# Attention scores regrouped into one full-depth and one half-depth product, with a shared raw buffer and re-timed q/k/v steps

A Trainium2 kernel in raw Bass, reviewed for correctness before it was run.

## The reference

~~~python
import numpy as np
import jax
import jax.numpy as jnp
def _softmax(x, axis=-1):
    return jax.nn.softmax(x, axis=axis)
def _gelu(x):
    return jax.nn.gelu(x, approximate=True)
def _silu(x):
    return jax.nn.silu(x)
def _sigmoid(x):
    return jax.nn.sigmoid(x)
def _layernorm(x, axis=-1, eps=1e-05):
    m = jnp.mean(x, axis=axis, keepdims=True)
    v = jnp.var(x, axis=axis, keepdims=True)
    return (x - m) / jnp.sqrt(v + eps)
def _scatter_add(tgt, idx, src, axis=0):
    return tgt.at[idx].add(src)
def _segment_sum(src, seg, n):
    return jax.ops.segment_sum(src, seg, n)
kernel_name = 'mk_sandwich_d1_jaxref_r4_185ccd'
def setup_inputs(seed: int=0):
    np.random.seed(seed)
    _w = jnp.asarray
    def _L0_attn_setup():
        import jax, jax.numpy as jnp
        import numpy as np
        EMBED = 1024
        HEADS = 16
        HEAD_DIM = EMBED // HEADS
        ROT = 64
        B, S = (1, 512)
        MASK_VAL = -1000000000.0
        def _rotate_every_two(x):
            r = jnp.stack((x[..., 1::2], x[..., ::2]), axis=-1)
            return r.reshape(x.shape)
        def _fixed_pos_embedding(seq_len, rot_dim):
            inv_freq = 1.0 / 10000.0 ** (jnp.arange(0, rot_dim, 2, dtype=jnp.float32) / rot_dim)
            t = jnp.arange(seq_len, dtype=jnp.float32)
            sinusoid = jnp.einsum('i,j->ij', t, inv_freq)
            return (jnp.sin(sinusoid), jnp.cos(sinusoid))
        def _apply_rotary(x, sin, cos):
            sin = jnp.repeat(sin[None, :, None, :], 2, axis=3)
            cos = jnp.repeat(cos[None, :, None, :], 2, axis=3)
            return x * cos + _rotate_every_two(x) * sin
        key = jax.random.key(seed)
        ks = jax.random.split(key, 5)
        sc = 0.02
        return {'hidden_states': jax.random.normal(ks[0], (B, S, EMBED), jnp.float32), 'Wq': jax.random.normal(ks[1], (EMBED, EMBED), jnp.float32) * sc, 'Wk': jax.random.normal(ks[2], (EMBED, EMBED), jnp.float32) * sc, 'Wv': jax.random.normal(ks[3], (EMBED, EMBED), jnp.float32) * sc, 'Wo': jax.random.normal(ks[4], (EMBED, EMBED), jnp.float32) * sc}
    _L0_attn_in = _L0_attn_setup()
    def _L0_ffn_setup():
        import jax, jax.numpy as jnp
        import numpy as np
        ALPHA = 32
        R = 16
        SCALING = ALPHA / R
        key = jax.random.key(seed)
        k1, k2, k3, k4 = jax.random.split(key, 4)
        B_, S, D = (4, 512, 1024)
        H, r, O = (8, R, 1024)
        x = jax.random.normal(k1, (B_, S, D), dtype=jnp.float32)
        A = jax.random.normal(k2, (H, r, D), dtype=jnp.float32) * 0.02
        Bm = jax.random.normal(k3, (H, O, r), dtype=jnp.float32) * 0.02
        Wr = jax.random.normal(k4, (H, D), dtype=jnp.float32) * 0.02
        br = jnp.zeros((H,), dtype=jnp.float32)
        return {'x': x, 'A': A, 'B': Bm, 'Wr': Wr, 'br': br}
    _L0_ffn_in = _L0_ffn_setup()
    _d = {'L0_attn_hidden_states': _L0_attn_in['hidden_states'], 'L0_attn_Wq': _L0_attn_in['Wq'], 'L0_attn_Wk': _L0_attn_in['Wk'], 'L0_attn_Wv': _L0_attn_in['Wv'], 'L0_attn_Wo': _L0_attn_in['Wo'], 'L0_ffn_A': _L0_ffn_in['A'], 'L0_ffn_B': _L0_ffn_in['B'], 'L0_ffn_Wr': _L0_ffn_in['Wr'], 'L0_ffn_br': _L0_ffn_in['br']}
    _x0 = _d['L0_attn_hidden_states']
    _d['L0_attn_hidden_states'] = jax.random.normal(jax.random.fold_in(jax.random.key(seed), 1), (4, 512, 1024), dtype=_x0.dtype)
    del _x0
    return _d
def reference(L0_attn_hidden_states, L0_attn_Wq, L0_attn_Wk, L0_attn_Wv, L0_attn_Wo, L0_ffn_A, L0_ffn_B, L0_ffn_Wr, L0_ffn_br):
    def _L0_attn_ref(hidden_states, Wq, Wk, Wv, Wo):
        import jax, jax.numpy as jnp
        import numpy as np
        EMBED = 1024
        HEADS = 16
        HEAD_DIM = EMBED // HEADS
        ROT = 64
        B, S = (1, 512)
        MASK_VAL = -1000000000.0
        def _rotate_every_two(x):
            r = jnp.stack((x[..., 1::2], x[..., ::2]), axis=-1)
            return r.reshape(x.shape)
        def _fixed_pos_embedding(seq_len, rot_dim):
            inv_freq = 1.0 / 10000.0 ** (jnp.arange(0, rot_dim, 2, dtype=jnp.float32) / rot_dim)
            t = jnp.arange(seq_len, dtype=jnp.float32)
            sinusoid = jnp.einsum('i,j->ij', t, inv_freq)
            return (jnp.sin(sinusoid), jnp.cos(sinusoid))
        def _apply_rotary(x, sin, cos):
            sin = jnp.repeat(sin[None, :, None, :], 2, axis=3)
            cos = jnp.repeat(cos[None, :, None, :], 2, axis=3)
            return x * cos + _rotate_every_two(x) * sin
        b, s, e = hidden_states.shape
        q = (hidden_states @ Wq).reshape(b, s, HEADS, HEAD_DIM)
        k = (hidden_states @ Wk).reshape(b, s, HEADS, HEAD_DIM)
        v = (hidden_states @ Wv).reshape(b, s, HEADS, HEAD_DIM)
        sin, cos = _fixed_pos_embedding(s, ROT)
        q = jnp.concatenate([_apply_rotary(q[..., :ROT], sin, cos), q[..., ROT:]], axis=-1)
        k = jnp.concatenate([_apply_rotary(k[..., :ROT], sin, cos), k[..., ROT:]], axis=-1)
        q = q.transpose(0, 2, 1, 3)
        k = k.transpose(0, 2, 1, 3)
        v = v.transpose(0, 2, 1, 3)
        logits = jnp.einsum('bhqd,bhkd->bhqk', q, k)
        causal = jnp.tril(jnp.ones((s, s), dtype=bool))[None, None]
        logits = jnp.where(causal, logits, MASK_VAL)
        logits = logits / jnp.sqrt(jnp.float32(HEAD_DIM))
        attn = jax.nn.softmax(logits, axis=-1)
        out = jnp.einsum('bhqk,bhkd->bhqd', attn, v)
        out = out.transpose(0, 2, 1, 3).reshape(b, s, e)
        return out @ Wo
    def _L0_ffn_ref(x, A, B, Wr, br):
        import jax, jax.numpy as jnp
        import numpy as np
        ALPHA = 32
        R = 16
        SCALING = ALPHA / R
        H = A.shape[0]
        router_logits = jnp.einsum('bsd,hd->bsh', x, Wr) + br
        scores = H * jax.nn.softmax(router_logits, axis=-1)
        low = jnp.einsum('bsd,hrd->bshr', x, A)
        out = jnp.einsum('bshr,hor,bsh->bso', low, B, scores)
        return SCALING * out
    x = L0_attn_hidden_states
    x = x + _layernorm(_L0_attn_ref(_layernorm(x, axis=-1), L0_attn_Wq, L0_attn_Wk, L0_attn_Wv, L0_attn_Wo), axis=-1)
    x = x + _layernorm(_L0_ffn_ref(_layernorm(x, axis=-1), L0_ffn_A, L0_ffn_B, L0_ffn_Wr, L0_ffn_br), axis=-1)
    return x
_drawn_inputs = setup_inputs
def setup_inputs(seed=0):
    import zlib
    import numpy as np
    out = dict(_drawn_inputs(seed))
    spreads = {'L0_ffn_br': (0.0, 0.1)}
    factors = {}
    for name, (base, spread) in spreads.items():
        noise = np.random.default_rng([zlib.crc32(name.encode()), seed]).standard_normal(out[name].shape)
        drawn = base * np.exp(spread * noise) if base else spread * noise
        out[name] = jnp.asarray(drawn.astype(out[name].dtype))
    for name, factor in factors.items():
        out[name] = (out[name] * factor).astype(out[name].dtype)
    return out
~~~

## The kernel before

This version passed the check below.

Parts that the change does not touch are left out, as marked.

~~~python
from contextlib import ExitStack
import concourse.bass as bass
from concourse import mybir
F32 = mybir.dt.float32
F32R = mybir.dt.float32r
ALU = mybir.AluOpType
ACT = mybir.ActivationFunctionType
AX = mybir.AxisListType
P = 128
EMBED = 1024
SEQ = 512
BATCHES = 4
HEADS = 16
DH = EMBED // HEADS
TOKENS = BATCHES * SEQ
KC = EMBED // P
PAIRS = HEADS // 2
QT = SEQ // P
STEPS = 2 * QT
HALVES = 2
UNITS = PAIRS * BATCHES
UPH = UNITS // HALVES
GROUP_MM = 3 * KC
MM_STEP = 3 * GROUP_MM // STEPS
TILES = TOKENS // P
EXPERTS = 8
RANK = 16
HR = EXPERTS * RANK
LOGITS = EXPERTS
WLT = 256
LN_STEPS = 5
ARW = HR + LOGITS
SCORE_SCALE = float(EXPERTS) * (32.0 / RANK)
EPS = 1e-5
MASKED = -1e30
SOFT = DH ** -0.5
CHUNKS = 8
SWAP = [p ^ 1 for p in range(32)]
def sandwich_kernel(nc, x, wqkv, wo, ar, bt, br, cos, sin, scratch, out):
    with ExitStack() as ctx:
        def sb(stack, name, shape, dt=F32):
            return stack.enter_context(nc.sbuf_tensor(name, shape, dt))
        def sem(name):
            return ctx.enter_context(nc.semaphore(name))
        bank = [ctx.enter_context(nc.psum_tensor(f"bank{i}", [P, 512], F32)) for i in range(8)]
        grp_ps = bank[0:2]
        sc_ps = bank[2:4]
        pt_ps = bank[4:6]
        o_ps = bank[6]
        tr_ps = bank[7]
        y_ps = [grp_ps, sc_ps]
        big_hi = sb(ctx, "big_hi", [P, 8192], F32R)
        big_lo = sb(ctx, "big_lo", [P, 8192], F32R)
# ... lines 54 to 63 left out
        oT = xin[:, :, :].rearrange("p i (c t) -> p i c t", c=KC)
        ident = sb(ctx, "ident", [P, P])
        stats = sb(ctx, "stats", [P, 2, 6])
        mv = sb(ctx, "mv", [P, 2])
        ve = sb(ctx, "ve", [P, 1])
        lnv = sb(ctx, "lnv", [P, 1])
        r0 = sb(ctx, "r0", [P, 1])
        rr = sb(ctx, "rr", [P, 1])
        cc = sb(ctx, "cc", [P, 1])
        rstd = sb(ctx, "rstd", [P, 1])
        nmr = sb(ctx, "nmr", [P, 1])
        sB = ExitStack()
        qk_hi = sb(sB, "qk_hi", [P, 2, 2, SEQ], F32R)
        qk_lo = sb(sB, "qk_lo", [P, 2, 2, SEQ], F32R)
        v_hl = sb(sB, "v_hl", [P, 2, QT, 2, 2 * DH], F32R)
        mask = sb(sB, "mask", [P, SEQ])
        cos_sb = sb(sB, "cos_sb", [P, SEQ])
        sin_sb = sb(sB, "sin_sb", [P, SEQ])
        raw = sb(sB, "raw", [P, SEQ])
        swapped = sb(sB, "swapped", [P, SEQ])
        rot_c = sb(sB, "rot_c", [P, SEQ])
        rot_s = sb(sB, "rot_s", [P, SEQ])
        vraw = sb(sB, "vraw", [P, SEQ])
        neg = sb(sB, "neg", [P, 2, SEQ])
        prob = sb(sB, "prob", [P, 4, SEQ])
        pT_hi = sb(sB, "pT_hi", [P, 2, QT, SEQ], F32R)
        pT_lo = sb(sB, "pT_lo", [P, 2, QT, SEQ], F32R)
        nmax = sb(sB, "nmax", [P, 4])
        rsum = sb(sB, "rsum", [P, 4])
        rinv = sb(sB, "rinv", [P, 4])
        o_low = sb(sB, "o_low", [DH, SEQ])
        o_sum = sb(sB, "o_sum", [DH, 2, SEQ])
        xn = sb(sB, "xn", [P, 2, EMBED])
        wo_raw = [w_raw[:, 0, :], w_raw[:, 1, :], w_raw[:, 2, :], xn[:, 0, :], xn[:, 1, :]]
        sB.close()
        sC = ExitStack()
        ar_hi = sb(sC, "ar_hi", [P, KC, ARW], F32R)
# ... lines 101 to 183 left out
        def late(count, first):
            return not isinstance(count, int) or count >= first
        def real(u):
            return not isinstance(u, int) or 0 <= u < UNITS
        def trailing(u, s, lag):
# ... lines 189 to 191 left out
        def x_fill(batch, c):
            v_before = {0: 0, 1: 0, 2: UPH - 2, 3: UPH - 1}[batch] + (1 if batch >= 2 and c >= 2 else 0)
            return CHUNKS * batch + c + v_before
        def v_fill(u, half):
            chunks = 2 * CHUNKS if half == 0 else 4 * CHUNKS
            if isinstance(u, int):
# ... lines 198 to 232 left out
        def _(sp):
# ... lines 234 to 248 left out
            def load_wo(c):
# ... lines 250 to 252 left out
                elif c == 3:
                    sp.wait_ge(tr_done, x_fill(3, CHUNKS - 1) + 1)
                elif c >= 5:
                    sp.wait_ge(wo_lo_done[(c - 5) % 2], (c - 5) // 2 + 1)
# ... lines 257 to 270 left out
            sp.dma_start(cos_sb[:, :], cos).then_inc(tables_in, 16)
            sp.dma_start(sin_sb[:, :], sin).then_inc(tables_in, 16)
            load_w(1, 0, 0)
            load_w(2, 0, 0)
# ... lines 275 to 309 left out
            for h in range(2):
                sp.wait_ge(o_out[h], 16 * UNITS)
            load_xres(0, 0)
            sp.dma_start(ar_raw[:, :, :], ar).then_inc(ffn_in, 16)
# ... lines 314 to 335 left out
        def _(pool):
            pool.memset(ident[:, :], 0.0).then_inc(consts, 1)
            pool.memset(mask[:, :], 0.0).then_inc(consts, 1)
            pool.wait_ge(consts, 2)
            pool.affine_select(out=ident[:, :], in_=ident[:, :], compare_op=ALU.not_equal, fill=1.0,
                               base=0, pattern=[[-1, P]], channel_multiplier=1).then_inc(consts, 1)
            diag = mask[:, SEQ - P:SEQ]
            pool.affine_select(out=diag, in_=diag, compare_op=ALU.is_ge, fill=MASKED,
                               base=0, pattern=[[-1, P]], channel_multiplier=1).then_inc(consts, 1)
            pool.wait_ge(tables_in, 32)
            def divide(u, s):
                a, q, g = trailing(u, s, 1)
                if real(a):
                    pool.wait_ge(inv_done, g + 1)
                    pool.sem_inc(gate_pool, 1)
                    p = prob[:, q % 4, 0:P * (q % QT + 1)]
                    pool.tensor_scalar(p, p, rinv[:, q % 4:q % 4 + 1], 1.0, ALU.mult, ALU.mult
                                       ).then_inc(prob_done, 1)
            def rotate(u, k):
                m = 2 * u + k
                pool.wait_ge(grp_read, 3 * u + k + 1)
                if late(m, 1):
                    pool.wait_ge(rot_done, m)
                    pool.wait_ge(qk_hi_done, m)
                    pool.wait_ge(qk_lo_done, m)
                pool.tensor_tensor(rot_c[:, :], raw[:, :], cos_sb[:, :], ALU.mult).then_inc(rot_mul, 1)
                pool.wait_ge(swap_done, m + 1)
                pool.tensor_tensor(rot_s[:, :], swapped[:, :], sin_sb[:, :], ALU.mult).then_inc(rot_mul, 1)
            def w_low(m, n):
                pool.wait_ge(w_hi_done[m], n + 1)
                pool.tensor_tensor(w_lo[:, m, :], w_raw[:, m, :], w_hi[:, m, :].bitcast(F32), ALU.subtract
                                   ).then_inc(w_lo_done[m], 1)
            for m in range(3):
                w_low(m, 0)
            def slot(pair, b, half):
                u = 2 * pair + b + UPH * half
                n = pair + PAIRS * half
                for s in range(STEPS):
                    divide(u, s)
                    if s == 2 and b == 0 and real(u) and late(n, 1):
                        w_low(2, n)
                    if s in (5, 7) and b == 1 and not (isinstance(u, int) and u >= UNITS - 1):
                        w_low(s // 7, n + 1)
                    if real(u) and s in (3, 6):
                        rotate(u, s // 6)
                    if isinstance(u, int) and u == UNITS and s % 2:
                        pool.wait_ge(wo_hi_done, s + 1)
                        pool.tensor_tensor(wo_lo[:, s, :], wo_raw[s % 5], wo_hi[:, s, :].bitcast(F32), ALU.subtract
                                           ).then_inc(wo_lo_done[1], 1)
            run_slots(pool, slot)
            def oT_low(t, i):
                pool.wait_ge(oT_hi_done, t + 1)
                pool.tensor_tensor(oT_lo[:, i, :, :], oT[:, i, :, :], oT_hi[:, i, :, :].bitcast(F32), ALU.subtract
                                   ).then_inc(oT_lo_done, 1)
            oT_low(0, 0)
            oT_low(1, 1)
            def turn(t, i):
                if tiled(t - 2):
                    pool.wait_ge(normed, ln_third(t - 2) + 1)
                    pool.tensor_tensor(res[:, i, :], res[:, i, :], x1[:, i, :], ALU.add).then_inc(res_done, 1)
                if tiled(t + 2) and not (isinstance(t, int) and t >= TILES - 2):
                    oT_low(t + 2, i)
            turn(0, 0)
            turn(1, 1)
            turn(2, 0)
            turn(3, 1)
            with pool.Fori(4, TILES - 2, 2) as t:
                turn(t, 0)
                turn(t + 1, 1)
# ... lines 405 to 407 left out
        def _(act):
# ... lines 409 to 418 left out
            def x_normal(n):
                act.wait_ge(ln_dve, LN_STEPS * (n + 1))
                if n >= 2:
                    act.wait_ge(tr_done, x_fill((n - 2) // 4, 2 * ((n - 2) % 4) + 1) + 1)
                normal(xn[:, n % 2, :], xin[:, n % 2, :]).then_inc(normed, 1)
            def x_chunk(batch, c):
                act.wait_ge(tr_done, x_fill(batch, c) + 1)
                if batch >= 2 and c == 0:
                    act.wait_ge(grp_done, 3 * (UPH - 3 + batch))
                dst = xT_hi[:, batch % 2, 4 * (c % 2):4 * (c % 2) + 4, P * (c // 2):P * (c // 2) + P]
                act.activation(dst, x_bank(batch, c)[:, :].rearrange("p (c t) -> p c t", c=4), ACT.Copy).then_inc(tr_hi, 1)
            def w_high(m, n):
                act.wait_ge(w_in[m], 16 * n + 16)
                if late(n, 1):
                    act.wait_ge(grp_done, 6 * n - 2 + m)
                act.activation(w_hi[:, m, :], w_raw[:, m, :], ACT.Copy).then_inc(w_hi_done[m], 1)
            def exponent(u, s):
                a, q, g = trailing(u, s, 1)
                if real(a):
                    n = P * (q % QT + 1)
                    act.wait_ge(neg_done, g + 1)
                    if late(g, 4):
                        act.wait_ge(t_done, g - 3)
                    act.activation(prob[:, q % 4, 0:n], neg[:, q % 2, 0:n], ACT.Exp, scale=-1.0,
                                   bias=nmax[:, q % 4:q % 4 + 1], accum_out=rsum[:, q % 4:q % 4 + 1]
                                   ).then_inc(exp_done, 1)
            def pt_high(u, s):
                a, q, g = trailing(u, s, 3)
                if real(a):
                    i, h = q % QT, q // QT
                    act.wait_ge(t_done, g + 1)
                    if late(a, 1):
                        act.wait_ge(pv_done, 2 * a + h - 1)
                    act.activation(pT_hi[:, h, 0:i + 1, P * i:P * i + P],
                                   pt_ps[q % 2][:, 0:P * (i + 1)].rearrange("p (j t) -> p j t", j=i + 1),
                                   ACT.Copy).then_inc(pt_hi_done, 1)
            def qk_raw(u, b, k):
                m = 2 * u + k
                act.wait_ge(grp_done, 3 * u + k + 1)
                if late(m, 1):
                    act.wait_ge(rot_done, m)
                act.activation(raw[:, :], grp_ps[(b + k) % 2][:, :], ACT.Copy).then_inc(grp_read, 1)
            def qk_high(u, b, k):
                act.wait_ge(rot_done, 2 * u + k + 1)
                if late(u, 2):
                    act.wait_ge(s_done, STEPS * (u - 1))
                act.activation(qk_hi[:, b, k, :], rot_c[:, :], ACT.Copy).then_inc(qk_hi_done, 1)
            def v_raw(u, b, fill):
                act.wait_ge(grp_done, 3 * u + 3)
                act.wait_ge(tr_done, fill)
                act.activation(vraw[:, :], grp_ps[b][:, :], ACT.Copy).then_inc(grp_read, 1)
            def v_high(u, b, fill):
                act.wait_ge(tr_done, fill + 1)
                if late(u, 2):
                    act.wait_ge(pv_done, 2 * (u - 1))
                act.activation(v_hl[:, b, :, :, 0:DH].rearrange("p j h d -> p (j h) d"),
                               tr_ps[:, :].rearrange("p (j d) -> p j d", d=DH), ACT.Copy).then_inc(tr_hi, 1)
            def o_lower(a, h):
                n = 2 * a + h
                act.wait_ge(pv_done, n + 1)
                if late(n, 1):
                    act.wait_ge(osum_done, n)
                act.activation(o_low[:, :], o_ps[DH:2 * DH, :], ACT.Copy).then_inc(olow_done, 1)
            def slot(pair, b, half):
                u = 2 * pair + b + UPH * half
                n = pair + PAIRS * half
                fill = v_fill(u, half)
                for s in range(STEPS):
                    batch, tiles, chunks = x_turns(u, s)
                    exponent(u, s)
                    for t in tiles:
                        ln_start(t)
                    if s == 0 and real(u - 1):
                        v_raw(u - 1, 1 - b, v_fill(u - 1, half) + 1)
                    if s == 1 and real(u - 2):
                        o_lower(u - 2, 0)
                    if s == 5 and real(u - 2):
                        o_lower(u - 2, 1)
                    if s == 2 and real(u - 1):
                        v_high(u - 1, 1 - b, fill)
                    pt_high(u, s)
                    if real(u):
                        if s == 1 and b == 0 and late(n, 1):
                            w_high(2, n)
                        if s == 3:
                            qk_raw(u, b, 0)
                        if s == 4:
                            qk_high(u, b, 0)
                        if s == 5:
                            qk_raw(u, b, 1)
                        if s == 7:
                            qk_high(u, b, 1)
                        if b == 1 and not (isinstance(u, int) and u == UNITS - 1):
                            if s == 4:
                                w_high(0, n + 1)
                            if s == 6:
                                w_high(1, n + 1)
                    for c in chunks:
                        x_chunk(batch, c)
                    for t in tiles:
                        x_normal(t)
                    if isinstance(u, int) and u == UNITS:
                        wo_high(s)
                    if isinstance(u, int) and u == UNITS + 1 and s < 2:
                        oT_high(s, s, 16)
            def wo_high(c):
                act.wait_ge(grp_done, 3 * UNITS)
                act.wait_ge(wo_in[c % 5], 16 * (c // 5 + 1))
                act.activation(wo_hi[:, c, :], wo_raw[c % 5], ACT.Copy).then_inc(wo_hi_done, 1)
            def oT_high(t, i, count):
                act.wait_ge(oT_in[i], count)
                if late(t, 2):
                    act.wait_ge(y_done, t - 1)
                act.activation(oT_hi[:, i, :, :], oT[:, i, :, :], ACT.Copy).then_inc(oT_hi_done, 1)
            act.preload_act_table_set("natural_log_exp_and_others")
            for n in range(5):
# ... lines 535 to 544 left out
            def x2T_high(t, k):
# ... lines 546 to 548 left out
                act.activation(x2T_hi[:, 4 * k:4 * k + 4, :], tr_ps[:, :].rearrange("p (c t) -> p c t", c=4),
                               ACT.Copy).then_inc(x2T_hi_done, 1)
            def turn(t, i):
                if tiled(t - 2):
# ... lines 553 to 578 left out
                if middle:
                    act.wait_ge(wlt_done, t)
                    if late(t, 2):
                        act.wait_ge(e_done, t - 1)
                    act.activation(wlT_hi[:, :], o_ps[:, WLT:WLT + P], ACT.Copy).then_inc(wlT_hi_done, 1)
                if tiled(t):
                    ln_rstd(ln_second(t))
                    normal(xn2[:, :], x1[:, i, :]).then_inc(normed, 1)
                if isinstance(t, int) and t == 0:
                    act.wait_ge(ffn_in, 48)
                    act.activation(ar_hi[:, :, :], ar_raw[:, :, :], ACT.Copy).then_inc(ffn_hi_done, 1)
                    act.activation(bt_hi[:, :], bt_raw[:, :], ACT.Copy).then_inc(ffn_hi_done, 1)
            turn(0, 0)
            turn(1, 1)
# ... lines 593 to 600 left out
        def _(dve):
# ... lines 602 to 608 left out
            def ln_variance(n):
# ... lines 610 to 612 left out
                dve.wait_ge(ln_stat, 3 * n + 3)
                dve.tensor_scalar(ve[:, :], mv[:, 1:2], EPS, None, ALU.add).then_inc(ln_dve, 1)
            def ln_scale(n):
                dve.wait_ge(ln_act, 2 * n + 2)
                dve.wait_ge(ln_dve, LN_STEPS * n + 1)
                dve.scalar_tensor_tensor(out=rr[:, :], in0=r0[:, :], scalar=ve[:, 0:1], in1=r0[:, :],
                                         op0=ALU.mult, op1=ALU.mult).then_inc(ln_dve, 1)
                dve.wait_ge(ln_dve, LN_STEPS * n + 2)
                dve.tensor_scalar(cc[:, :], rr[:, :], -0.5, 1.5, ALU.mult, ALU.add).then_inc(ln_dve, 1)
                if late(n, 1):
                    dve.wait_ge(normed, n)
                dve.wait_ge(ln_dve, LN_STEPS * n + 3)
                dve.tensor_tensor(rstd[:, :], cc[:, :], r0[:, :], ALU.mult).then_inc(ln_dve, 1)
                dve.wait_ge(ln_dve, LN_STEPS * n + 4)
                dve.scalar_tensor_tensor(out=nmr[:, :], in0=mv[:, 0:1], scalar=-1.0, in1=rstd[:, :],
                                         op0=ALU.mult, op1=ALU.mult).then_inc(ln_dve, 1)
            def x_variance(n):
                dve.wait_ge(x_in[n % 2], 16 * (n // 2 + 1))
                ln_stats([xin[:, n % 2, 0:512], xin[:, n % 2, 512:1024]])
                ln_variance(n)
            def x_chunk(batch, c):
# ... lines 634 to 636 left out
                dve.tensor_tensor(xT_lo[at], x_bank(batch, c)[:, :].rearrange("p (c t) -> p c t", c=4),
                                  xT_hi[at].bitcast(F32), ALU.subtract).then_inc(tr_lo, 1)
            def negate(u, s):
                a, q, g = trailing(u, s, 1)
                if real(a):
                    n = P * (q % QT + 1)
                    dve.wait_ge(s_done, g + 1)
                    if late(g, 2):
                        dve.wait_ge(exp_done, g - 1)
                    dve.sem_inc(gate_dve, 1)
                    dve.tensor_tensor_reduce(neg[:, q % 2, 0:n], sc_ps[q % 2][:, 0:n], mask[:, SEQ - n:SEQ],
                                             -SOFT, 3e38, ALU.add, ALU.min, nmax[:, q % 4:q % 4 + 1]
                                             ).then_inc(neg_done, 1)
            def invert(u, s):
                a, q, g = trailing(u, s, 1)
                if real(a):
                    dve.wait_ge(exp_done, g + 1)
                    if late(g, 4):
                        dve.wait_ge(prob_done, g - 3)
                    dve.reciprocal(rinv[:, q % 4:q % 4 + 1], rsum[:, q % 4:q % 4 + 1]).then_inc(inv_done, 1)
            def pt_low(u, s):
                a, q, g = trailing(u, s, 3)
                if real(a):
                    i, h = q % QT, q // QT
                    dve.wait_ge(pt_hi_done, g + 1)
                    at = (slice(None), h, slice(0, i + 1), slice(P * i, P * i + P))
                    dve.tensor_tensor(pT_lo[at], pt_ps[q % 2][:, 0:P * (i + 1)].rearrange("p (j t) -> p j t", j=i + 1),
                                      pT_hi[at].bitcast(F32), ALU.subtract).then_inc(pt_lo_done, 1)
            def swap(u, k):
                m = 2 * u + k
                dve.wait_ge(grp_read, 3 * u + k + 1)
                if late(m, 1):
                    dve.wait_ge(rot_mul, 2 * m)
                dve.sem_inc(gate_dve, 1)
                dve.stream_shuffle(swapped[:, :], raw[:, :], SWAP).then_inc(swap_done, 1)
            def rotate(u, k):
                m = 2 * u + k
                dve.wait_ge(rot_mul, 2 * m + 2)
                dve.tensor_tensor(rot_c[:, :], rot_c[:, :], rot_s[:, :], ALU.add).then_inc(rot_done, 1)
            def qk_low(u, b, k):
                dve.wait_ge(qk_hi_done, 2 * u + k + 1)
                dve.tensor_tensor(qk_lo[:, b, k, :], rot_c[:, :], qk_hi[:, b, k, :].bitcast(F32), ALU.subtract
                                  ).then_inc(qk_lo_done, 1)
            def v_low(b, fill):
                dve.wait_ge(tr_hi, fill + 1)
                dve.tensor_tensor(v_hl[:, b, :, :, DH:2 * DH].rearrange("p j h d -> p (j h) d"),
                                  tr_ps[:, :].rearrange("p (j d) -> p j d", d=DH),
                                  v_hl[:, b, :, :, 0:DH].rearrange("p j h d -> p (j h) d").bitcast(F32),
                                  ALU.subtract).then_inc(tr_lo, 1)
            def o_add(a, h):
                dve.wait_ge(olow_done, 2 * a + h + 1)
                if late(a, 1):
                    dve.wait_ge(o_out[h], 16 * a)
                dve.tensor_tensor(o_sum[:, h, :], o_ps[0:DH, :], o_low[:, :], ALU.add).then_inc(osum_done, 1)
            def slot(pair, b, half):
                u = 2 * pair + b + UPH * half
                fill = v_fill(u, half)
                for s in range(STEPS):
                    batch, tiles, chunks = x_turns(u, s)
                    negate(u, s)
                    for t in tiles:
                        x_variance(t)
                    if s == 0 and real(u - 1):
                        qk_low(u - 1, 1 - b, 1)
                    if s == 1 and real(u - 2):
                        o_add(u - 2, 0)
                    if s == 5 and real(u - 2):
                        o_add(u - 2, 1)
                    if real(u):
                        if s == 3:
                            swap(u, 0)
                        if s == 4:
                            rotate(u, 0)
                        if s == 6:
                            swap(u, 1)
                        if s == 7:
                            rotate(u, 1)
                    invert(u, s)
                    if s == 2 and real(u - 1):
                        v_low(1 - b, fill)
                    pt_low(u, s)
                    if real(u):
                        if s == 4:
                            qk_low(u, b, 0)
                    for t in tiles:
                        ln_scale(t)
                    for c in chunks:
                        x_chunk(batch, c)
                    if isinstance(u, int) and u == UNITS and s % 2 == 0:
                        dve.wait_ge(wo_hi_done, s + 1)
                        dve.tensor_tensor(wo_lo[:, s, :], wo_raw[s % 5], wo_hi[:, s, :].bitcast(F32), ALU.subtract
                                          ).then_inc(wo_lo_done[0], 1)
            dve.wait_ge(consts, 4)
            for n in range(5):
                x_variance(n)
                if n:
# ... lines 733 to 737 left out
            for h in range(2):
                dve.wait_ge(o_out[h], 16 * UNITS)
            def turn(t, i):
                middle = tiled(t - 1) and not (isinstance(t, int) and t > TILES)
                if tiled(t - 2):
                    dve.wait_ge(e_done, t - 1)
                    layernorm(ln_third(t - 2), [e[:, :] for e in pt_ps])
                if middle:
                    for k in range(2):
                        dve.wait_ge(x2T_hi_done, 2 * (t - 1) + k + 1)
                        dve.tensor_tensor(x2T_lo[:, 4 * k:4 * k + 4, :],
                                          tr_ps[:, :].rearrange("p (c t) -> p c t", c=4),
                                          x2T_hi[:, 4 * k:4 * k + 4, :].bitcast(F32), ALU.subtract
                                          ).then_inc(x2T_lo_done, 1)
                if tiled(t):
# ... lines 753 to 755 left out
                if middle:
                    m = 5 * (t - 1)
                    dve.wait_ge(low_done, t)
                    dve.tensor_tensor(logit[:, :], o_ps[:, HR:ARW], br_sb[:, :], ALU.add).then_inc(soft_dve, 1)
                    dve.wait_ge(soft_dve, m + 1)
                    dve.tensor_reduce(lmax[:, :], logit[:, :], AX.X, ALU.max, negate=True).then_inc(soft_dve, 1)
                if tiled(t):
                    ln_scale(ln_first(t))
                if middle:
# ... lines 765 to 772 left out
                    dve.tensor_tensor(wlow[:, :].rearrange("p (h r) -> p h r", h=EXPERTS),
                                      o_ps[:, 0:HR].rearrange("p (h r) -> p h r", h=EXPERTS),
                                      score[:, :].rearrange("p (h o) -> p h o", o=1).to_broadcast([P, EXPERTS, RANK]),
                                      ALU.mult).then_inc(wlow_done, 1)
                if tiled(t):
                    dve.wait_ge(normed, ln_first(t) + 1)
                    dve.wait_ge(xres_in[i], 8 * (t - i) + 16)
                    if late(t, 2):
                        dve.wait_ge(res_done, t - 1)
                    dve.tensor_tensor(x1[:, i, :], z[:, :], xres[:, i, :], ALU.add).then_inc(x1_done, 1)
                if middle:
                    dve.wait_ge(wlT_hi_done, t)
# ... lines 785 to 789 left out
                if isinstance(t, int) and t == 0:
                    dve.wait_ge(ffn_hi_done, 2)
                    dve.tensor_tensor(ar_lo[:, :, :], ar_raw[:, :, :], ar_hi[:, :, :].bitcast(F32), ALU.subtract
                                      ).then_inc(ffn_lo_done, 1)
                    dve.tensor_tensor(bt_lo[:, :], bt_raw[:, :], bt_hi[:, :].bitcast(F32), ALU.subtract
                                      ).then_inc(ffn_lo_done, 1)
            turn(0, 0)
# ... lines 797 to 805 left out
        def _(pe):
            def products(dst, terms, first, last):
                for n, (lhsT, rhs) in enumerate(terms):
                    mm = pe.matmul(dst, lhsT, rhs, start=first and n == 0, stop=last and n == len(terms) - 1)
                return mm
            def x_chunk(batch, c):
# ... lines 812 to 814 left out
                if reads > 0:
                    pe.wait_ge(tr_hi, reads)
                    pe.wait_ge(tr_lo, reads)
                for k in range(4):
                    col = P * (4 * (c % 2) + k)
                    last = pe.transpose(x_bank(batch, c)[:, P * k:P * k + P], xn[:, c // 2 % 2, col:col + P], ident[:, :])
                last.then_inc(tr_done, 1)
            def v_turn(u, fill):
                pe.wait_ge(grp_read, 3 * u + 3)
                pe.wait_ge(tr_hi, fill)
                pe.wait_ge(tr_lo, fill)
                for k in range(QT):
                    last = pe.transpose(tr_ps[:, P * k:P * k + P], vraw[:, P * k:P * k + P], ident[:, :])
                last.then_inc(tr_done, 1)
            def project(u, b, n, half, first, count):
                for mm in range(first, first + count):
                    k, at = mm // GROUP_MM, mm % GROUP_MM
                    c, part = at // 3, at % 3
                    if at == 0:
                        pe.wait_ge(w_hi_done[k], n + 1)
                        pe.wait_ge(w_lo_done[k], n + 1)
                        if late(3 * u + k, 2):
                            pe.wait_ge(grp_read, 3 * u + k - 1)
                        if isinstance(u, int) and u in (0, 1, UPH, UPH + 1) and k == 0:
                            f = x_fill(2 * half + b, CHUNKS - 1) + 1
                            pe.wait_ge(tr_hi, f)
                            pe.wait_ge(tr_lo, f)
                    w = (w_lo if part == 2 else w_hi)[:, k, P * c:P * c + P]
                    xt = (xT_lo if part == 1 else xT_hi)[:, b, c, :]
                    done = pe.matmul(grp_ps[(b + k) % 2][:, :], w, xt, start=at == 0, stop=at == GROUP_MM - 1)
                    if at == GROUP_MM - 1:
                        done.then_inc(grp_done, 1)
            def scores(u, s, b):
                a, q, g = trailing(u, s, 1)
                if real(a):
                    ab = (b + 1 + (s - 1) // STEPS) % 2
                    i, h = q % QT, q // QT
                    if q == 0:
                        pe.wait_ge(qk_lo_done, 2 * a + 2)
                        pe.wait_ge(qk_hi_done, 2 * a + 2)
                    if late(g, 2):
                        pe.wait_ge(neg_done, g - 1)
                    rows = slice(DH * h, DH * h + DH)
                    qc, kc = slice(P * i, P * i + P), slice(0, P * i + P)
                    q_hi, q_lo = qk_hi[rows, ab, 0, qc], qk_lo[rows, ab, 0, qc]
                    k_hi, k_lo = qk_hi[rows, ab, 1, kc], qk_lo[rows, ab, 1, kc]
                    products(sc_ps[q % 2][:, kc], [(q_hi, k_hi), (q_hi, k_lo), (q_lo, k_hi)], True, True
                             ).then_inc(s_done, 1)
            def turn_probs(u, s):
                a, q, g = trailing(u, s, 3)
                if real(a):
                    pe.wait_ge(prob_done, g + 1)
                    if late(g, 2):
                        pe.wait_ge(pt_hi_done, g - 1)
                        pe.wait_ge(pt_lo_done, g - 1)
                    for j in range(q % QT + 1):
                        last = pe.transpose(pt_ps[q % 2][:, P * j:P * j + P], prob[:, q % 4, P * j:P * j + P],
                                            ident[:, :])
                    last.then_inc(t_done, 1)
            def attend(a, b, h, fill):
                if real(a):
                    g = STEPS * a + QT * h + QT - 1
                    pe.wait_ge(pt_hi_done, g + 1)
                    pe.wait_ge(pt_lo_done, g + 1)
                    if h == 0:
                        pe.wait_ge(tr_hi, fill)
                        pe.wait_ge(tr_lo, fill)
                    if late(2 * a + h, 1):
                        pe.wait_ge(osum_done, 2 * a + h)
                    for j in range(QT):
                        cols = slice(P * j, SEQ)
                        v = v_hl[:, b, j, h, :]
                        last = products(o_ps[:, cols], [(v, pT_hi[:, h, j, cols]), (v, pT_lo[:, h, j, cols])],
                                        j == 0, j == QT - 1)
                    last.then_inc(pv_done, 1)
            def y_half(t, i, k, c0, c1):
                if k == 0 and c0 == 0:
                    if isinstance(t, int) and t == 0:
                        pe.wait_ge(grp_read, 3 * UNITS)
                    pe.wait_ge(oT_hi_done, t + 1)
                    pe.wait_ge(oT_lo_done, t + 1)
# ... lines 896 to 905 left out
                if k == 1 and c1 == KC:
                    last.then_inc(y_done, 1)
            def slot(pair, b, half):
                u = 2 * pair + b + UPH * half
# ... lines 910 to 935 left out
            run_slots(pe, slot)
            pe.wait_ge(neg_done, STEPS * UNITS)
            pe.wait_ge(osum_done, HEADS * BATCHES)
            def x2_turn(t, k):
# ... lines 940 to 944 left out
                for c in range(4):
                    last = pe.transpose(tr_ps[:, P * c:P * c + P], xn2[:, P * (4 * k + c):P * (4 * k + c) + P],
                                        ident[:, :])
                last.then_inc(x2t_done, 1)
            def low_rank(t):
                if isinstance(t, int) and t == 0:
# ... lines 951 to 954 left out
                for c in range(KC):
# ... lines 956 to 958 left out
                    last = products(o_ps[:, 0:ARW], [(x2T_hi[:, c, :], ar_hi[:, c, :]), (x2T_lo[:, c, :], ar_hi[:, c, :]),
                                                     (x2T_hi[:, c, :], ar_lo[:, c, :])], c == 0, c == KC - 1)
                last.then_inc(low_done, 1)
            def experts(t):
                pe.wait_ge(wlT_hi_done, t + 1)
# ... lines 964 to 966 left out
                for k in range(2):
                    cols = slice(512 * k, 512 * k + 512)
                    last = products(pt_ps[k][:, :], [(wlT_hi[:, :], bt_hi[:, cols]), (wlT_lo[:, :], bt_hi[:, cols]),
                                                     (wlT_hi[:, :], bt_lo[:, cols])], True, True)
                last.then_inc(e_done, 1)
            def turn(t, i):
                running = tiled(t) and not (isinstance(t, int) and t == 0)
# ... lines 974 to 976 left out
                if tiled(t - 2):
                    pe.wait_ge(wlow_done, t - 1)
                    pe.transpose(o_ps[:, WLT:WLT + P], wlow[:, :], ident[:, :]).then_inc(wlt_done, 1)
                if running:
                    y_half(t, i, 0, 5, KC)
# ... lines 982 to 1004 left out
def kernel(L0_attn_hidden_states, L0_attn_Wq, L0_attn_Wk, L0_attn_Wv, L0_attn_Wo, L0_ffn_A, L0_ffn_B, L0_ffn_Wr,
# ... lines 1006 to 1016 left out
    br = np.tile(np.asarray(L0_ffn_br)[None, :], (P, 1))
    inv = (np.float32(1.0) / np.float32(10000.0) ** (np.arange(0, DH, 2, dtype=np.float32) / np.float32(DH)))
    angle = np.tile(np.repeat(inv.astype(np.float32), 2), 2)[:, None] * np.arange(SEQ, dtype=np.float32)[None, :]
# ... lines 1020 to 1030 left out
    args = {n: nc.dram_tensor(f"in_{n}", a.shape, F32, kind="ExternalInput").ap() for n, a in arrays.items()}
    scratch = nc.dram_tensor("attention_out", (HEADS, DH, TOKENS), F32, kind="Internal").ap()
    out = nc.dram_tensor("out", (TOKENS, EMBED), F32, kind="ExternalOutput").ap()
# ... lines 1034 to 1038 left out
~~~

## The change

The three split-precision score products, each 64 rows deep, become two. For head h, `q_hl` holds q_hi on the head's own rows and q_lo on the other 64, and `k_hh` holds k_hi on both halves. One 128-row matmul then gives q_hi·k_hi + q_lo·k_hi, and a 64-row matmul adds q_hi·k_lo. `vraw` and `rot_s` are dropped: v goes through `raw`, and the sine product is written in place over `swapped`. Rotation, splitting and weight conversion are moved within the eight-step slot to shorten the chain into the scores.

~~~diff
--- before.py
+++ after.py
@@ -72,19 +72,18 @@
         cc = sb(ctx, "cc", [P, 1])
         rstd = sb(ctx, "rstd", [P, 1])
         nmr = sb(ctx, "nmr", [P, 1])
         sB = ExitStack()
-        qk_hi = sb(sB, "qk_hi", [P, 2, 2, SEQ], F32R)
-        qk_lo = sb(sB, "qk_lo", [P, 2, 2, SEQ], F32R)
+        q_hl = sb(sB, "q_hl", [P, 2, 2, SEQ], F32R)
+        k_hh = sb(sB, "k_hh", [P, 2, 2, SEQ], F32R)
+        k_lo = sb(sB, "k_lo", [P, 2, SEQ], F32R)
         v_hl = sb(sB, "v_hl", [P, 2, QT, 2, 2 * DH], F32R)
         mask = sb(sB, "mask", [P, SEQ])
         cos_sb = sb(sB, "cos_sb", [P, SEQ])
         sin_sb = sb(sB, "sin_sb", [P, SEQ])
         raw = sb(sB, "raw", [P, SEQ])
         swapped = sb(sB, "swapped", [P, SEQ])
         rot_c = sb(sB, "rot_c", [P, SEQ])
-        rot_s = sb(sB, "rot_s", [P, SEQ])
-        vraw = sb(sB, "vraw", [P, SEQ])
         neg = sb(sB, "neg", [P, 2, SEQ])
         prob = sb(sB, "prob", [P, 4, SEQ])
         pT_hi = sb(sB, "pT_hi", [P, 2, QT, SEQ], F32R)
         pT_lo = sb(sB, "pT_lo", [P, 2, QT, SEQ], F32R)
@@ -355,13 +354,13 @@
                 m = 2 * u + k
                 pool.wait_ge(grp_read, 3 * u + k + 1)
                 if late(m, 1):
                     pool.wait_ge(rot_done, m)
-                    pool.wait_ge(qk_hi_done, m)
-                    pool.wait_ge(qk_lo_done, m)
+                    pool.wait_ge(qk_hi_done, 4 * u + 2 * k)
+                    pool.wait_ge(qk_lo_done, 4 * u + 2 * k)
                 pool.tensor_tensor(rot_c[:, :], raw[:, :], cos_sb[:, :], ALU.mult).then_inc(rot_mul, 1)
                 pool.wait_ge(swap_done, m + 1)
-                pool.tensor_tensor(rot_s[:, :], swapped[:, :], sin_sb[:, :], ALU.mult).then_inc(rot_mul, 1)
+                pool.tensor_tensor(swapped[:, :], swapped[:, :], sin_sb[:, :], ALU.mult).then_inc(rot_mul, 1)
             def w_low(m, n):
                 pool.wait_ge(w_hi_done[m], n + 1)
                 pool.tensor_tensor(w_lo[:, m, :], w_raw[:, m, :], w_hi[:, m, :].bitcast(F32), ALU.subtract
                                    ).then_inc(w_lo_done[m], 1)
@@ -370,15 +369,15 @@
             def slot(pair, b, half):
                 u = 2 * pair + b + UPH * half
                 n = pair + PAIRS * half
                 for s in range(STEPS):
+                    if real(u) and s in (3, 6):
+                        rotate(u, s // 6)
                     divide(u, s)
                     if s == 2 and b == 0 and real(u) and late(n, 1):
                         w_low(2, n)
-                    if s in (5, 7) and b == 1 and not (isinstance(u, int) and u >= UNITS - 1):
+                    if s in (4, 7) and b == 1 and not (isinstance(u, int) and u >= UNITS - 1):
                         w_low(s // 7, n + 1)
-                    if real(u) and s in (3, 6):
-                        rotate(u, s // 6)
                     if isinstance(u, int) and u == UNITS and s % 2:
                         pool.wait_ge(wo_hi_done, s + 1)
                         pool.tensor_tensor(wo_lo[:, s, :], wo_raw[s % 5], wo_hi[:, s, :].bitcast(F32), ALU.subtract
                                            ).then_inc(wo_lo_done[1], 1)
@@ -451,23 +450,31 @@
                         act.wait_ge(pv_done, 2 * a + h - 1)
                     act.activation(pT_hi[:, h, 0:i + 1, P * i:P * i + P],
                                    pt_ps[q % 2][:, 0:P * (i + 1)].rearrange("p (j t) -> p j t", j=i + 1),
                                    ACT.Copy).then_inc(pt_hi_done, 1)
-            def qk_raw(u, b, k):
+            def qk_raw(u, b, k, fill):
                 m = 2 * u + k
                 act.wait_ge(grp_done, 3 * u + k + 1)
-                if late(m, 1):
+                if k == 1:
                     act.wait_ge(rot_done, m)
+                elif late(u, 1):
+                    act.wait_ge(tr_done, fill + 1)
                 act.activation(raw[:, :], grp_ps[(b + k) % 2][:, :], ACT.Copy).then_inc(grp_read, 1)
-            def qk_high(u, b, k):
-                act.wait_ge(rot_done, 2 * u + k + 1)
+            def q_high(u, b):
+                act.wait_ge(rot_done, 2 * u + 1)
                 if late(u, 2):
                     act.wait_ge(s_done, STEPS * (u - 1))
-                act.activation(qk_hi[:, b, k, :], rot_c[:, :], ACT.Copy).then_inc(qk_hi_done, 1)
-            def v_raw(u, b, fill):
+                for h in range(2):
+                    own = slice(DH * h, DH * h + DH)
+                    act.activation(q_hl[own, b, h, :], rot_c[own, :], ACT.Copy).then_inc(qk_hi_done, 1)
+            def k_high(u, b, h):
+                own = slice(DH * h, DH * h + DH)
+                act.wait_ge(rot_done, 2 * u + 2)
+                act.activation(k_hh[own, b, h, :], rot_c[own, :], ACT.Copy).then_inc(qk_hi_done, 1)
+            def v_raw(u, b):
                 act.wait_ge(grp_done, 3 * u + 3)
-                act.wait_ge(tr_done, fill)
-                act.activation(vraw[:, :], grp_ps[b][:, :], ACT.Copy).then_inc(grp_read, 1)
+                act.wait_ge(rot_done, 2 * u + 2)
+                act.activation(raw[:, :], grp_ps[b][:, :], ACT.Copy).then_inc(grp_read, 1)
             def v_high(u, b, fill):
                 act.wait_ge(tr_done, fill + 1)
                 if late(u, 2):
                     act.wait_ge(pv_done, 2 * (u - 1))
@@ -484,13 +491,20 @@
                 n = pair + PAIRS * half
                 fill = v_fill(u, half)
                 for s in range(STEPS):
                     batch, tiles, chunks = x_turns(u, s)
+                    if s == 3 and real(u):
+                        qk_raw(u, b, 0, fill)
                     exponent(u, s)
+                    if real(u):
+                        if s == 4:
+                            q_high(u, b)
+                        if s == 7:
+                            k_high(u, b, 0)
                     for t in tiles:
                         ln_start(t)
                     if s == 0 and real(u - 1):
-                        v_raw(u - 1, 1 - b, v_fill(u - 1, half) + 1)
+                        v_raw(u - 1, 1 - b)
                     if s == 1 and real(u - 2):
                         o_lower(u - 2, 0)
                     if s == 5 and real(u - 2):
                         o_lower(u - 2, 1)
@@ -499,18 +513,14 @@
                     pt_high(u, s)
                     if real(u):
                         if s == 1 and b == 0 and late(n, 1):
                             w_high(2, n)
-                        if s == 3:
-                            qk_raw(u, b, 0)
-                        if s == 4:
-                            qk_high(u, b, 0)
                         if s == 5:
-                            qk_raw(u, b, 1)
+                            qk_raw(u, b, 1, fill)
                         if s == 7:
-                            qk_high(u, b, 1)
+                            k_high(u, b, 1)
                         if b == 1 and not (isinstance(u, int) and u == UNITS - 1):
-                            if s == 4:
+                            if s == 3:
                                 w_high(0, n + 1)
                             if s == 6:
                                 w_high(1, n + 1)
                     for c in chunks:
@@ -671,13 +681,19 @@
                 dve.stream_shuffle(swapped[:, :], raw[:, :], SWAP).then_inc(swap_done, 1)
             def rotate(u, k):
                 m = 2 * u + k
                 dve.wait_ge(rot_mul, 2 * m + 2)
-                dve.tensor_tensor(rot_c[:, :], rot_c[:, :], rot_s[:, :], ALU.add).then_inc(rot_done, 1)
-            def qk_low(u, b, k):
-                dve.wait_ge(qk_hi_done, 2 * u + k + 1)
-                dve.tensor_tensor(qk_lo[:, b, k, :], rot_c[:, :], qk_hi[:, b, k, :].bitcast(F32), ALU.subtract
-                                  ).then_inc(qk_lo_done, 1)
+                dve.tensor_tensor(rot_c[:, :], rot_c[:, :], swapped[:, :], ALU.add).then_inc(rot_done, 1)
+            def q_low(u, b, h):
+                own, other = slice(DH * h, DH * h + DH), slice(DH * (1 - h), DH * (1 - h) + DH)
+                dve.wait_ge(qk_hi_done, 4 * u + 1 + h)
+                dve.tensor_tensor(q_hl[other, b, h, :], rot_c[own, :], q_hl[own, b, h, :].bitcast(F32),
+                                  ALU.subtract).then_inc(qk_lo_done, 1)
+            def k_low(u, b, h):
+                own, other = slice(DH * h, DH * h + DH), slice(DH * (1 - h), DH * (1 - h) + DH)
+                dve.wait_ge(qk_hi_done, 4 * u + 3 + h)
+                dve.tensor_tensor(k_lo[own, b, :], rot_c[own, :], k_hh[own, b, h, :].bitcast(F32), ALU.subtract)
+                dve.tensor_copy(k_hh[other, b, h, :], k_hh[own, b, h, :]).then_inc(qk_lo_done, 1)
             def v_low(b, fill):
                 dve.wait_ge(tr_hi, fill + 1)
                 dve.tensor_tensor(v_hl[:, b, :, :, DH:2 * DH].rearrange("p j h d -> p (j h) d"),
                                   tr_ps[:, :].rearrange("p (j d) -> p j d", d=DH),
@@ -695,30 +711,28 @@
                     batch, tiles, chunks = x_turns(u, s)
                     negate(u, s)
                     for t in tiles:
                         x_variance(t)
-                    if s == 0 and real(u - 1):
-                        qk_low(u - 1, 1 - b, 1)
+                    if real(u):
+                        if s in (3, 6):
+                            swap(u, s // 6)
+                        if s in (4, 7):
+                            rotate(u, s // 7)
                     if s == 1 and real(u - 2):
                         o_add(u - 2, 0)
-                    if s == 5 and real(u - 2):
+                    if s == 6 and real(u - 2):
                         o_add(u - 2, 1)
-                    if real(u):
-                        if s == 3:
-                            swap(u, 0)
-                        if s == 4:
-                            rotate(u, 0)
-                        if s == 6:
-                            swap(u, 1)
-                        if s == 7:
-                            rotate(u, 1)
                     invert(u, s)
                     if s == 2 and real(u - 1):
                         v_low(1 - b, fill)
                     pt_low(u, s)
+                    if s == 0 and real(u - 1):
+                        k_low(u - 1, 1 - b, 1)
                     if real(u):
-                        if s == 4:
-                            qk_low(u, b, 0)
+                        if s in (4, 5):
+                            q_low(u, b, s - 4)
+                        if s == 7:
+                            k_low(u, b, 0)
                     for t in tiles:
                         ln_scale(t)
                     for c in chunks:
                         x_chunk(batch, c)
@@ -823,9 +837,9 @@
                 pe.wait_ge(grp_read, 3 * u + 3)
                 pe.wait_ge(tr_hi, fill)
                 pe.wait_ge(tr_lo, fill)
                 for k in range(QT):
-                    last = pe.transpose(tr_ps[:, P * k:P * k + P], vraw[:, P * k:P * k + P], ident[:, :])
+                    last = pe.transpose(tr_ps[:, P * k:P * k + P], raw[:, P * k:P * k + P], ident[:, :])
                 last.then_inc(tr_done, 1)
             def project(u, b, n, half, first, count):
                 for mm in range(first, first + count):
                     k, at = mm // GROUP_MM, mm % GROUP_MM
@@ -848,18 +862,17 @@
                 a, q, g = trailing(u, s, 1)
                 if real(a):
                     ab = (b + 1 + (s - 1) // STEPS) % 2
                     i, h = q % QT, q // QT
-                    if q == 0:
-                        pe.wait_ge(qk_lo_done, 2 * a + 2)
-                        pe.wait_ge(qk_hi_done, 2 * a + 2)
+                    if q % QT == 0:
+                        pe.wait_ge(qk_lo_done, 4 * a + 3 + h)
+                        pe.wait_ge(qk_hi_done, 4 * a + 3 + h)
                     if late(g, 2):
                         pe.wait_ge(neg_done, g - 1)
-                    rows = slice(DH * h, DH * h + DH)
+                    own = slice(DH * h, DH * h + DH)
                     qc, kc = slice(P * i, P * i + P), slice(0, P * i + P)
-                    q_hi, q_lo = qk_hi[rows, ab, 0, qc], qk_lo[rows, ab, 0, qc]
-                    k_hi, k_lo = qk_hi[rows, ab, 1, kc], qk_lo[rows, ab, 1, kc]
-                    products(sc_ps[q % 2][:, kc], [(q_hi, k_hi), (q_hi, k_lo), (q_lo, k_hi)], True, True
+                    products(sc_ps[q % 2][:, kc], [(q_hl[:, ab, h, qc], k_hh[:, ab, h, kc]),
+                                                   (q_hl[own, ab, h, qc], k_lo[own, ab, kc])], True, True
                              ).then_inc(s_done, 1)
             def turn_probs(u, s):
                 a, q, g = trailing(u, s, 3)
                 if real(a):
~~~

## The check

The check is the build for the chip, then a run in the instruction-level simulator with its race detector on. The run must end, and the outputs must be finite and agree with the reference within bounds. The ways it can end:

A. it passes
B. a data race: two accesses to the same memory (SBUF, PSUM or DRAM) that nothing orders, a PSUM bank conflict among them
C. a semaphore race: a wait that different increments can meet, or an increment or clear that is not ordered with a wait and can change what the wait sees
D. deadlock or hang: instructions wait on each other for ever, whether the build finds the cycle, the simulator stops, or the run times out
E. NaN or inf turns up in an output or on the way
F. wrong values: finite, but they differ from the reference by more than the check allows
G. a read of memory that was never written or still holds another tile's data, or an access out of bounds
H. the build refuses the kernel: no space, an operand or instruction that the hardware rules do not allow, or a check of the builder such as low-precision accumulation
I. the chip stops the program with an error

## The review, before the run

Notation: u is the unit and m = 2u+k. Scores of unit u run in slot u+1, steps 1 to 7, and in slot u+2, step 0.

**Least trusted place: `k_low`.** Its subtraction into `k_lo` carries no increment. Only the following `tensor_copy` has `.then_inc(qk_lo_done, 1)`.
- PE reads `k_lo`, and Pool overwrites `rot_c`, on the strength of that second instruction. This holds if the Vector engine completes in order; the Trainium skill's TensorE page calls its queue strict FIFO.
- The two instructions do not depend on each other. Both read `k_hh[own]`; one writes `k_lo[own]`, the other `k_hh[other]`. No same-engine read-after-write is exposed.
- The copy reads float32r without a bitcast, unlike the other vector reads of such tensors. The value is already rounded, so the copy is exact if the builder accepts it.

**Counts.** Per unit, `qk_hi_done` gains two from `q_high` and one from each `k_high`. `qk_lo_done` gains q_low 0, q_low 1, k_low 0, k_low 1, in that order.
- `q_low` waits for 4u+1+h and `k_low` for 4u+3+h. Both match.
- Scores wait for 4a+3+h at `q % QT == 0`. Head 0 needs three of the four and head 1 all four.
- Pool's `rot_c` write waits for 4u+2k on both. For k=0 that is all of unit u-1; for k=1 it is both q halves of unit u.

**Vector reads of its own `rot_c` sum.** `q_low` and `k_low` wait on `qk_hi_done`, which Scalar raises only after waiting on `rot_done`. Ordered.

**`raw`, now used three times.**
- q to k: `qk_raw` with k=1 waits for `rot_done` m. That implies both Pool products and the shuffle, since Pool waits for `swap_done`.
- k to v: `v_raw` waits for `rot_done` 2u+2.
- v to next q: `qk_raw` with k=0 waits for `tr_done` fill+1, the value `v_high` already waits for one step earlier. The transposes have finished and no new blocking arises.

**`swapped` in place.** The next shuffle waits for `rot_mul` 2m. The earlier Vector read by `rotate` is ordered through `rot_done`, the next raw copy and `grp_read`; for k=0 the path also passes through `v_raw` and the v transposes.

**Double buffers `q_hl`, `k_hh`, `k_lo`.** `q_high` waits for `s_done` 8(u-1), so all scores of u-2 are finished. `k_high` follows it on Scalar, and the Vector writes follow `qk_hi_done`. Head 1's `k_low` may overlap head 0's scores, but it touches partitions 64–127 of `k_lo` and the h=1 slice of `k_hh`.

**Layout and initialisation.** Own rows give q_hi·k_hi, other rows give q_lo·k_hi, and the second product gives q_hi·k_lo. These are the same three terms as before. Every row read has been written.

**Operands.** Vector's two SBUF inputs both start at `own`; only the output moves by 64 partitions. Matmul operands start at 0 or 64 together.

**PSUM.** The score group has one start and one stop. Bank alternation and the `neg_done` wait are unchanged.

**Deadlock.**
- Pool's step-3 rotate needs Scalar's step-3 raw copy, which comes first, and Vector's step-3 shuffle, which follows only `negate` and the x statistics. Step 6 has the same shape on Vector and Pool; its raw copy is Scalar's at step 5.
- `q_high` at step 4 needs Vector's `rotate`, placed before `invert`, with no wait back on Scalar's later work.
- `w_high(0)` at step 3 needs `grp_done` 6n+4 = 3u+1, which `qk_raw` already needed; group 0 ends at matmul 23, in PE step 2. Pool's `w_low(0)` at step 4 follows it. The weight load is in unseen SP code, a small residual risk.
- `o_add` for head 1 moves to step 6. It precedes that step's `pt_low`, which the next head-0 `attend` needs anyway.

**Space.** Removed: 8+8+2+2 KiB. Added: 8+8+4 KiB. Offsets from `neg` onward are unchanged. The visible FFN loads and vector work that reuse the area wait for both `o_out` semaphores.

Chances: A 0.81, B 0.06, C 0.01, D 0.04, E 0.01, F 0.02, G 0.01, H 0.03, I 0.01.

Forecast: A.

## The result

The version passed the check.

## Why

The run shows that, in the simulator, the whole version terminates, trips no race report and agrees with the reference within the check's bounds. It gives one verdict and does not isolate any single wait. The account below comes from the code.

**Renumbered split semaphores.** Each unit u now raises `qk_hi_done` and `qk_lo_done` four times each: q head 0, q head 1, k head 0, k head 1.
- The Vector engine issues these low parts at steps 4, 5 and 7 and at step 0 of the next slot, so the order matches the counts.
- `scores` waits for `4 * a + 3 + h`: three increments for head 0, all four for head 1.
- Pool's write of `rot_c` waits for `4 * u + 2 * k`. For k=0 the previous unit is fully split; for k=1 both q halves are.
- Keeping the old wait `m` would have been too weak. At u=0, k=1 it asks for one increment, so Pool could overwrite `rot_c` while `q_low` for head 1 still reads it. In later units the old number falls further behind.

**One `raw` for q, k and v.** Three waits on Scalar protect the three overwrites.
- k over q: `act.wait_ge(rot_done, m)`. That sum follows both Pool products, and the second product follows the shuffle.
- v over k: `act.wait_ge(rot_done, 2 * u + 2)`.
- The next q over v: `act.wait_ge(tr_done, fill + 1)`, which means the v transposes have read `raw`. `v_high`, one step earlier on Scalar, already waits for the same value, so this line restates an order that the program order gives.

**Sine product in place.** Pool writes `swapped` only after `swap_done` reaches m+1. The next shuffle waits for `rot_mul` 2m and, through `grp_read`, for a raw copy that itself follows `rot_done`. The earlier sum has therefore read `swapped`.

**Two slots of `q_hl`, `k_hh` and `k_lo`.** `q_high` waits for `s_done` at STEPS * (u - 1), so every score of unit u-2 is finished. `k_high` comes later on Scalar, and the Vector writes follow `qk_hi_done`. The head 1 writes that may overlap head 0's scores go to the h=1 slice of `k_hh` and to partitions 64–127 of `k_lo`.

**One increment for two instructions.** In `k_low` only the copy increments `qk_lo_done`. Neither instruction reads what the other writes, so only their order of completion matters. The race detector accepted that order. Putting the increment on the subtraction could have released PE before the other half of `k_hh` was written.

**Arithmetic.** The full-depth product sums q_hi·k_hi on the head's own rows and q_lo·k_hi on the other rows. The half-depth product adds q_hi·k_lo. These are the previous three terms. Had `q_hl[other]` been paired with anything but a copy of k_hi, the sum would no longer have been these three terms.

**Order within a step.** At step 3 Scalar copies `raw` before `exponent`, Vector shuffles before `invert`, and Pool rotates before `divide`. Vector's shuffle stood before `invert` already; it has only moved ahead of `o_add`, and nothing visible would have closed a cycle had it stayed behind. Had Scalar kept the copy after `exponent`, Pool would have waited longer, again with no visible cycle. The moves look like timing choices.

**Weights.** `w_high(0, n + 1)` needs `grp_done` 6n+4. With u = 2n+1 this equals 3u+1, the value `qk_raw` already needed at that step.

**Not settled.** The SP weight loads and most of the PE slot are left out above, so their part in the ordering rests on the pass alone. Whether the change makes the kernel faster is not shown.

## On a chip

No chip run is shown, so the order of `k_low`'s two instructions and the float32r rounding are confirmed only in the simulator. The Trainium skill's "VectorE: DVE Perf Modes" models an instruction whose output starts in another quadrant than the previous output as held until earlier Vector instructions finish. By the code the copy is such a case, with outputs starting at partitions 0 and 64, but that model was not tested here.

## The review in hindsight

The forecast was right. The deciding step was to number the four increments per unit in issue order and hold every wait against that numbering, then to give each of the three overwrites of `raw` its own wait. The claim that `w_high(0)` needs 6n+4 = 3u+1 was worked out too, which left only the unseen weight load open in that deadlock argument.

One argument was thinner than it needed to be. For the single increment in `k_low` the review leaned on the Vector queue being strict FIFO. For a chip, a further reason was visible in the code: the subtraction writes `k_lo[own]` and the copy writes `k_hh[other]`, so the two outputs start in different quadrants, a case in which the second instruction is modelled as held until the first has finished.

The remark that the copy reads float32r without a bitcast was left conditional on the builder. The pass closes it.

## What to carry to other kernels

When a split step begins to signal per head instead of once, list the increments per trip in issue order and recompute every wait on that semaphore, including those that only guard a later overwrite. When one buffer takes over the work of two, name for each overwrite the last reader of the old contents and the wait that follows it. When one increment on the later of two compute instructions on an engine covers both, check that neither reads or overwrites what the other writes.
